# A change to a kernel

A Trainium2 kernel in raw Bass. Each change is traced through the code before it is run; then its result is given, and at the end why.

## The inputs

From the reference program:

~~~python
kernel_name = 'mk_conv_seq_d4_conv_nchw512_r2_d4b286'
~~~

The reference program's inputs, by name, type and shape:

~~~text
x: float32 [1, 256, 32, 32]
L0_conv_w_qkv: float32 [384, 256]
L0_conv_w_proj: float32 [256, 128]
L0_conv_b_proj: float32 [256]
L0_conv_pos_bias: float32 [1, 8, 16, 16]
L0_conv_gamma: float32 [256]
L0_conv_beta: float32 [256]
L1_conv_gn_gamma: float32 [256]
L1_conv_gn_beta: float32 [256]
L1_conv_wq: float32 [256, 256]
L1_conv_bq: float32 [256]
L1_conv_wk: float32 [256, 256]
L1_conv_bk: float32 [256]
L1_conv_wv: float32 [256, 256]
L1_conv_bv: float32 [256]
L1_conv_wo: float32 [256, 256]
L1_conv_bo: float32 [256]
L2_conv_gamma: float32 [256]
L2_conv_beta: float32 [256]
L2_conv_w_qkv: float32 [768, 256]
L2_conv_b_qkv: float32 [768]
L2_conv_w_proj: float32 [256, 256]
L2_conv_b_proj: float32 [256]
L3_conv_Wq: float32 [128, 256]
L3_conv_bq: float32 [128]
L3_conv_Wk: float32 [128, 256]
L3_conv_bk: float32 [128]
L3_conv_Wv: float32 [256, 256]
L3_conv_bv: float32 [256]
L3_conv_Ws: float32 [32, 256]
L3_conv_bs: float32 [32]
L3_conv_We: float32 [32, 256]
L3_conv_be: float32 [32]
~~~

## The kernel

This version passes the check below.

~~~python
from contextlib import ExitStack
import concourse.bass as bass
from concourse import mybir
F32 = mybir.dt.float32
F32R = mybir.dt.float32r
ALU = mybir.AluOpType
ACT = mybir.ActivationFunctionType
AX = mybir.AxisListType
P = 128
C = 256
KC = C // P
N = 1024
HALF = 512
NH = 8
TILES = N // P
DP = 32
LEAD = (14, 12, 12)
LAG = 2
STEPS = NH * TILES
E_BUFS = 4
LAYERS = 3
HEAD_DIM = (16, 32, 32)
POS_ROWS = 4
SPLIT_ROWS = tuple(3 * d + (POS_ROWS if d == 16 else 0) for d in HEAD_DIM)
SHIFT_ROW = P - 2
RING = 3
REC_PARTS = 8
NORM_GROUP = 8
EPS_LN = 1e-5
EPS_GN = (None, 1e5, 1e-5)
L3_COLS = 128 + 128 + 256 + 32
L3_DIM = 32
RES = 16
W_COLS = (3 * 128 + C, 4 * C, 4 * C)
def attention_chain(nc, x, w0, w1, w2, w3, pos_bias, cols, row3, out):
    ctx = ExitStack()
    with ctx:
        def sb(name, shape, dt=F32):
            return ctx.enter_context(nc.sbuf_tensor(name, shape, dt))
        def sem(name):
            return ctx.enter_context(nc.semaphore(name))
        X = sb("X", [P, KC, N])
        XN = sb("XN", [P, KC, N])
        q_full = sb("q_full", [P, 4, HALF])
        qH = sb("qH", [P, 2, N], F32R)
        qL = sb("qL", [P, 2, N], F32R)
        kH = sb("kH", [P, 2, N], F32R)
        kL = sb("kL", [P, 2, N], F32R)
        q_stack = sb("q_stack", [P, NH, N], F32R)
        k_stack = sb("k_stack", [P, NH, N], F32R)
        V = sb("V", [P, TILES, NH * DP])
        E = sb("E", [P, E_BUFS, N])
        ones = sb("ones", [P, P])
        att = sb("att", [P, KC, N])
        pv_sb = sb("pv_sb", [P, 2, HALF])
        den_sb = sb("den_sb", [P, 2, HALF])
        rec_sb = sb("rec_sb", [P, HALF])
        W = [sb(f"W{l}", [P, KC, W_COLS[l]]) for l in range(LAYERS)]
        W3 = sb("W3", [P, KC, L3_COLS + L3_DIM])
        col = sb("col", [P, 40])
        max16 = sb("max16", [P, 2, 2 * TILES])
        negmax = sb("negmax", [P, 2, TILES])
        mH = sb("mH", [TILES, 2, P], F32R)
        mL = sb("mL", [TILES, 2, P], F32R)
        ident = sb("ident", [P, P])
        group_avg = sb("group_avg", [P, P])
        chan_avg = sb("chan_avg", [P, P])
        gather = sb("gather", [P, P])
        sums_sb = sb("sums_sb", [P, HALF])
        stats = sb("stats", [P, KC, 2, 6])
        rstd8 = sb("rstd8", [P, 2, TILES])
        spare = sb("spare", [P, 2])
        mv = sb("mv", [P, KC, 2])
        gsmall = sb("gsmall", [P, 8, KC])
        qbias = sb("qbias", [P, 2])
        obias = sb("obias", [P, KC])
        eps = sb("eps", [P, 3])
        posH = sb("posH", [NH, N], F32R)
        posL = sb("posL", [NH, N], F32R)
        bias3 = sb("bias3", [P, L3_COLS])
        gate = sb("gate", [P, 4, TILES])
        energy = sb("energy", [P, 3, KC, L3_DIM])
        esum = sb("esum", [P, 3, KC])
        pos_v = E[0:NH, 1, 0:HALF].rearrange("p (y x) -> p y x", x=RES)
        pos_t = E[0:NH, 1, HALF:N].rearrange("p (y x) -> p y x", x=RES)
        pos_in = E[0:NH, 3, 0:RES * RES].rearrange("p (y x) -> p y x", x=RES)
        Ke = att[0:L3_DIM, 0, :]
        attT = att[0:L3_DIM, 1, 0:C]
        pos = att[0:NH, 0, :]
        QKV3 = E[:, :, :].rearrange("p a (b n) -> p (a b) n", n=HALF)
        QS3 = V[:, :, 0:L3_DIM]
        QK3 = V[:, :, P:2 * P]
        S = ctx.enter_context(nc.psum_tensor("S", [P, 2 * RING, HALF], F32))
        B = S[:, 0:RING, :]
        A = S[:, RING:2 * RING, :]
        PV = ctx.enter_context(nc.psum_tensor("PV", [P, HALF], F32))
        M = ctx.enter_context(nc.psum_tensor("M", [P, HALF], F32))
        B_PROJ, GAM, BET = [(0, 1), (12, 13), (24, 25)], [(2, 3), (14, 15), (26, 27)], [(4, 5), (16, 17), (28, 29)]
        BQ, BK, BV = [None, (6, 7), (18, 19)], [None, (8, 9), (20, 21)], [None, (10, 11), (22, 23)]
        BE = 30
        x_in, cols_in, w_in, w_v, pos_dma, row_in, out_dma = ([sem(f"x_in{i}") for i in range(2)], sem("cols_in"),
                                                         [sem(f"w_in{l}") for l in range(4)], sem("w_v"),
                                                         sem("pos_dma"), sem("row_in"), sem("out_dma"))
        const_set, ones_set, v_ones = sem("const_set"), sem("ones_set"), sem("v_ones")
        pool_chain, dve_chain, act_chain = sem("pool_chain"), sem("dve_chain"), sem("act_chain")
        pos_ready, pos_rows, one_rows_in, stacks_clear = sem("pos_ready"), sem("pos_rows"), sem("one_rows_in"), sem("stacks_clear")
        xn_ready = sem("xn_ready")
        qbias_set = sem("qbias_set")
        proj_done, proj_used = sem("proj_done"), sem("proj_used")
        high_ready, full_late = sem("high_ready"), sem("full_late")
        split_ready = sem("split_ready")
        stack_dma = [sem(f"stack_dma{h}") for h in range(NH)]
        a_done, a_used = sem("a_done"), sem("a_used")
        negmax_ready, rows_done, rows_used = sem("negmax_ready"), sem("rows_done"), sem("rows_used")
        shift_dma = [sem(f"shift_dma{i}") for i in range(2)]
        b_done, e_ready, pv_done, pv_used = sem("b_done"), sem("e_ready"), sem("pv_done"), sem("pv_used")
        sums_ready, gathered = sem("sums_ready"), sem("gathered")
        rec_ready, att_ready, att_tail = sem("rec_ready"), sem("att_ready"), sem("att_tail")
        out_done, x_ready = sem("out_done"), sem("x_ready")
        stats_in, stat_ready, stat_done = sem("stats_in"), sem("stat_ready"), sem("stat_done")
        sd_ready = sem("sd_ready")
        vb_done = sem("vb_done")
        ln_in, ln_done, sq_ready = sem("ln_in"), sem("ln_done"), sem("sq_ready")
        rstd_ready, ln_scaled, ln_out, eps_read = sem("rstd_ready"), sem("ln_scaled"), sem("ln_out"), sem("eps_read")
        t_done, t_used, qs_ready, en_done, gate_sums, max_ready = sem("t_done"), sem("t_used"), sem("qs_ready"), sem("en_done"), sem("gate_sums"), sem("max_ready")
        attn3, at_done, at_used, ke_done, ke_used, vo_done, fin_ready = (sem("attn3"), sem("at_done"), sem("at_used"),
            sem("ke_done"), sem("ke_used"), sem("vo_done"), sem("fin_ready"))
        UNITS = [[("q", 0, 0), ("q", 0, 1), ("k", 0, 0), ("k", 0, 1), ("v", 0, 4), ("v", 4, 4)]]
        for _ in range(2):
            UNITS.append([("q", 0, 0), ("q", 0, 1), ("k", 0, 0), ("k", 0, 1)] + [("v", t, 2) for t in (0, 2, 4, 6)]
                         + [("q", 1, 0), ("q", 1, 1), ("k", 1, 0), ("k", 1, 1)])
        UNIT0 = [sum(len(u) for u in UNITS[:l]) for l in range(LAYERS)]
        QK0 = [sum(sum(x[0] != "v" for x in u) for u in UNITS[:l]) for l in range(LAYERS)]
        def qk_index(l, n):
            return QK0[l] + sum(x[0] != "v" for x in UNITS[l][:n])
        LATE = [{}, {8: 8, 9: 9, 10: 10, 11: 11}, {8: 8, 9: 9, 10: 10, 11: 11}]
        STACK_DMAS = 6
        def stack_count(l):
            return 16 * STACK_DMAS * (l + 1)
        REC_LAYER = 3 * REC_PARTS + 3
        def rec_count(l, h):
            return l * REC_LAYER + (REC_PARTS * (h // 2 + 1) if h < 6 else 3 * REC_PARTS + (1 if h == 6 else 3))
        def score_unit(i):
            return i // (2 * TILES), i // 2 % TILES, i % 2
        ROWS_STEP = TILES // 2
        p0 = SPLIT_ROWS[0] - POS_ROWS
        UNIT_ORDER = (0, 2, 1, 3)
        QUARTER = HALF // 2
        block = ctx.enter_context(nc.Block())
        def head_source(l, h):
            return (0, 16 * h) if l == 0 else (h // 4, DP * (h % 4))
        def load_stack(eng, l, h, operands="qk"):
            c, p = head_source(l, h)
            rows = HEAD_DIM[l]
            for name in operands:
                stack, parts = (q_stack, (qH, qH, qL)) if name == "q" else (k_stack, (kH, kL, kH))
                for blk, src in enumerate(parts):
                    eng.dma_start(stack[rows * blk:rows * (blk + 1), h, :].bitcast(F32),
                                  src[p:p + rows, c, :].bitcast(F32)).then_inc(stack_dma[h], 16)
        @block.sync
        def _(sp):
            sp.dma_start(W[0][:, :, 0:2 * P], w0[:, :, 0:2 * P]).then_inc(w_in[0], 16)
            for half in range(2):
                sp.dma_start(X[:, :, HALF * half:HALF * (half + 1)],
                             x[:, :, HALF * half:HALF * (half + 1)].rearrange("c p n -> p c n")).then_inc(x_in[half], 16)
            sp.dma_start(W[0][:, :, 2 * P:], w0[:, :, 2 * P:]).then_inc(w_v, 16)
            sp.dma_start(W[1][:, :, :], w1).then_inc(w_in[1], 16)
            sp.dma_start(W[2][:, :, :], w2).then_inc(w_in[2], 16)
            sp.dma_start(W3[:, :, :], w3).then_inc(w_in[3], 16)
            sp.dma_start(bias3[:, :], row3.to_broadcast([P, L3_COLS])).then_inc(row_in, 16)
            for part, src in enumerate((posH, posL)):
                sp.wait_ge(pos_ready, part + 1)
                if part == 0:
                    sp.wait_ge(stacks_clear, 3)
                for dst, r in ((q_stack, p0 + 2 + part), (k_stack, p0 + part)):
                    sp.dma_start(dst[r:r + 1, :, :].bitcast(F32), src[:, :].bitcast(F32)).then_inc(pos_rows, 16)
            def shift_rows(l, h):
                n = l * NH + h
                sp.wait_ge(rows_used, 2 * (n + 1))
                for r, src in ((0, mH), (1, mL)):
                    row = SHIFT_ROW + r
                    sp.dma_start(q_stack[row:row + 1, h, :].bitcast(F32)
                                 .rearrange("o (t c) -> o t c", t=TILES),
                                 src[:, n % 2, :].bitcast(F32)).then_inc(shift_dma[n % 2], 16)
            for l in range(LAYERS):
                if l:
                    sp.wait_ge(b_done, 2 * STEPS * l)
                for part, name in enumerate("qk"):
                    sp.wait_ge(split_ready, QK0[l] + 2 * (part + 1))
                    load_stack(sp, l, 0, name)
                load_stack(sp, l, 1)
                for h in range(NH):
                    if h + 2 == 4 and l:
                        sp.wait_ge(split_ready, QK0[l] + 8)
                    if h + 2 < NH:
                        load_stack(sp, l, h + 2)
                    shift_rows(l, h)
            for n in range(4):
                sp.wait_ge(fin_ready, n + 1)
                sp.dma_start(out[n // 2, :, HALF * (n % 2):HALF * (n % 2 + 1)],
                             XN[:, n // 2, HALF * (n % 2):HALF * (n % 2 + 1)]).then_inc(out_dma, 16)
            sp.wait_ge(out_dma, 64)
        @block.gpsimd
        def _(pool):
            pool.dma_start(pos_in[:, :, :], pos_bias[0]).then_inc(pos_dma, 16)
            pool.memset(ones[:, :], 1.0).then_inc(ones_set, 1)
            pool.memset(k_stack[:, :, :].bitcast(F32), 0.0).then_inc(stacks_clear, 1)
            pool.memset(ident[:, :], 0.0).then_inc(pool_chain, 1)
            pool.memset(group_avg[:, :], 1.0 / NORM_GROUP).then_inc(pool_chain, 1)
            pool.memset(chan_avg[:, :], 1.0 / C).then_inc(const_set, 1)
            pool.memset(gather[:, :], 0.0).then_inc(pool_chain, 1)
            pool.memset(eps[:, 0:1], EPS_LN).then_inc(const_set, 1)
            pool.memset(eps[:, 1:2], EPS_GN[1]).then_inc(const_set, 1)
            pool.memset(eps[:, 2:3], EPS_GN[2]).then_inc(const_set, 1)
            pool.wait_ge(pool_chain, 3)
            pool.affine_select(out=ident[:, :], in_=ident[:, :], compare_op=ALU.not_equal, fill=1.0, base=0,
                               pattern=[[-1, P]], channel_multiplier=1).then_inc(const_set, 1)
            for par in range(2):
                for part in range(2):
                    out_cols = gather[:, 64 * part:64 * (part + 1)].rearrange("p (g j) -> p g j", j=DP)
                    pool.affine_select(out=out_cols, in_=out_cols, compare_op=ALU.not_equal, fill=1.0,
                                       base=-64 * par - DP // 2 * part, pattern=[[-DP, 2], [part - 1, DP]],
                                       channel_multiplier=1).then_inc(pool_chain, 1)
                if par == 0:
                    pool.wait_ge(pool_chain, 5)
            pool.memset(spare[:, 0:1], 0.0).then_inc(const_set, 1)
            ga = group_avg[:, :].rearrange("p (g j) -> p g j", j=NORM_GROUP)
            pool.affine_select(out=ga, in_=ga, compare_op=ALU.is_ge, fill=0.0, base=0,
                               pattern=[[-NORM_GROUP, P // NORM_GROUP], [0, NORM_GROUP]],
                               channel_multiplier=1).then_inc(pool_chain, 1)
            pool.wait_ge(pool_chain, 8)
            pool.affine_select(out=ga, in_=ga, compare_op=ALU.is_ge, fill=0.0, base=NORM_GROUP - 1,
                               pattern=[[NORM_GROUP, P // NORM_GROUP], [0, NORM_GROUP]],
                               channel_multiplier=-1).then_inc(const_set, 1)
            pool.memset(V[:, :, :], 1.0).then_inc(v_ones, 1)
            pool.wait_ge(stacks_clear, 3)
            for dst, r in ((q_stack, p0), (k_stack, p0 + 2), (k_stack, SHIFT_ROW)):
                pool.dma_start(dst[r:r + 2, :, :].bitcast(F32), ones[:, :]).then_inc(one_rows_in, 16)
            for l in range(LAYERS):
                for unit in LATE[l].values():
                    kind, c, half = UNITS[l][unit]
                    i, cols_ = qk_index(l, unit), slice(HALF * half, HALF * (half + 1))
                    pool.wait_ge(proj_used, UNIT0[l] + unit + 1)
                    pool.wait_ge(split_ready, i)
                    pool.tensor_tensor((qL if kind == "q" else kL)[:, c, cols_], q_full[:, i % 4, :],
                                       (qH if kind == "q" else kH)[:, c, cols_].bitcast(F32),
                                       ALU.subtract).then_inc(split_ready, 1)
                for h in range(NH):
                    n = l * NH + h
                    r = 64 * (h % 2)
                    last = h == NH - 1
                    if last:
                        pool.wait_ge(rec_ready, rec_count(l, h) - 1)
                    else:
                        pool.wait_ge(rec_ready, rec_count(l, h))
                    if h == 0 and l:
                        pool.wait_ge(out_done, 4 * l)
                    wide = QUARTER if last else HALF
                    for half in range(2):
                        src = slice(r + DP * half, r + DP * half + DP)
                        pool.tensor_tensor(att[DP * (h % 4):DP * (h % 4) + DP, h // 4, HALF * half:HALF * half + wide],
                                           pv_sb[src, h // 2 % 2, 0:wide], rec_sb[src, 0:wide], ALU.mult).then_inc(att_ready, 1)
        @block.scalar
        def _(act):
            act.dma_start(col[:, :], cols).then_inc(cols_in, 16)
            act.wait_ge(ones_set, 1)
            act.activation(q_stack[:, NH // 2:NH, :], ones[:, 0:1].to_broadcast([P, NH // 2 * N]).rearrange("p (h n) -> p h n", n=N),
                           ACT.Copy, scale=0.0).then_inc(stacks_clear, 1)
            chain = [0]
            def link(ins):
                chain[0] += 1
                ins.then_inc(act_chain, 1)
                act.wait_ge(act_chain, chain[0])
            def project_out(l, n):
                kind, c, half = UNITS[l][n]
                u = UNIT0[l] + n
                act.wait_ge(proj_done, u + 1)
                if kind == "v":
                    t, tiles = c, half
                    if l == 0:
                        act.activation(V[:, t:t + tiles, :].rearrange("p t (h d) -> p t h d", d=DP)[:, :, :, 0:16],
                                       B[:, u % RING, :].rearrange("p (t h d) -> p t h d", t=tiles, d=16),
                                       ACT.Copy).then_inc(proj_used, 1)
                    else:
                        act.activation(V[:, t:t + tiles, :], B[:, u % RING, :].rearrange("p (t d) -> p t d", t=tiles),
                                       ACT.Copy).then_inc(proj_used, 1)
                    return
                i = qk_index(l, n)
                high = (qH if kind == "q" else kH)[:, c, HALF * half:HALF * (half + 1)]
                scale = float(HEAD_DIM[l]) ** -0.5 if kind == "q" else 1.0
                bias = 0.0
                if l:
                    bias = qbias[:, c:c + 1] if kind == "q" else col[:, BK[l][c]:BK[l][c] + 1]
                if i >= 4:
                    act.wait_ge(split_ready, i - 3)
                late = n in LATE[l].values()
                first = act.activation(q_full[:, i % 4, :], B[:, u % RING, :], ACT.Identity, bias=bias, scale=scale)
                if late:
                    first.then_inc(full_late, 1)
                    act.activation(high, B[:, u % RING, :], ACT.Identity, bias=bias, scale=scale).then_inc(proj_used, 1)
                else:
                    first.then_inc(proj_used, 1)
            def probabilities(l, i):
                h, t, half = score_unit(i)
                g, v = l * STEPS + i // 2, 2 * l * STEPS + i
                if g >= E_BUFS and half == 0:
                    act.wait_ge(pv_done, g + 1 - E_BUFS)
                act.wait_ge(b_done, v + 1)
                act.activation(E[:, g % E_BUFS, HALF * half:HALF * (half + 1)], B[:, v % RING, :],
                               ACT.Exp).then_inc(e_ready, 1)
            def sums_out(h):
                act.wait_ge(pv_done, TILES * (h + 1))
                if h:
                    act.wait_ge(gathered, h)
                act.activation(sums_sb[:, :], PV[:, :], ACT.Copy).then_inc(sums_ready, 1)
            def pv_out(l, h):
                n = l * NH + h
                r = 64 * (h % 2)
                if l:
                    act.wait_ge(pv_done, TILES * (n + 1))
                else:
                    act.wait_ge(gathered, h + 1)
                bank = PV if l else M
                if n >= 4:
                    before = (l, h - 4) if h >= 4 else (l - 1, h + NH - 4)
                    act.wait_ge(rec_ready, rec_count(*before))
                    act.wait_ge(att_ready, 2 * (n - 3))
                if l and h == 3:
                    act.wait_ge(att_tail, 2 * l)
                slot = h // 2 % 2
                act.activation(den_sb[r:r + 64, slot, :], bank[64:128, :], ACT.Copy).then_inc(pv_used, 1)
                act.activation(pv_sb[r:r + 64, slot, :], bank[0:64, :], ACT.Copy).then_inc(pv_used, 1)
            for l in range(LAYERS):
                if l == 1:
                    for i, u in enumerate(UNIT_ORDER):
                        cs = slice(HALF * (u % 2), HALF * (u % 2 + 1))
                        act.wait_ge(ln_in, i + 1)
                        act.activation(XN[:, u // 2, cs], att[:, u // 2, cs], ACT.Square).then_inc(sq_ready, 1)
                    act.wait_ge(ln_done, 3)
                    act.activation(rstd8[:, 0, :], M[:, 8:8 + TILES], ACT.Sqrt, bias=eps[:, 0:1]).then_inc(sd_ready, 1)
                    for i, u in enumerate(UNIT_ORDER):
                        c, cs = u // 2, slice(HALF * (u % 2), HALF * (u % 2 + 1))
                        act.wait_ge(ln_scaled, i + 1)
                        act.activation(X[:, c, cs], X[:, c, cs], ACT.Identity, scale=col[:, GAM[0][c]:GAM[0][c] + 1],
                                       bias=col[:, BET[0][c]:BET[0][c] + 1]).then_inc(ln_out, 1)
                if l:
                    act.wait_ge(stat_done, 2 * l)
                    act.activation(gsmall[:, 4, :], M[:, 4:6], ACT.Sqrt,
                                   bias=eps[:, l:l + 1]).then_inc(sd_ready, 1)
                    act.activation(spare[:, 1:2], eps[:, 0:1], ACT.Exp).then_inc(eps_read, 1)
                    act.wait_ge(qbias_set, l)
                for n in range(len(UNITS[l])):
                    if l == 0 and n == 4:
                        act.wait_ge(v_ones, 1)
                    project_out(l, n)
                for s in range(0, STEPS, 2):
                    if s % TILES == 0 and s:
                        if l:
                            pv_out(l, s // TILES - 1)
                        else:
                            sums_out(s // TILES - 1)
                    for i in range(2 * s, 2 * s + 4):
                        probabilities(l, i)
                    if l == 0 and s % TILES == 2 and s > TILES:
                        pv_out(l, s // TILES - 1)
                if l == 0:
                    sums_out(NH - 1)
                pv_out(l, NH - 1)
                if l < 2:
                    if l == 0:
                        act.wait_ge(const_set, 7)
                    else:
                        act.wait_ge(eps_read, 2)
                    act.activation(spare[:, 0:1], eps[:, 0:1], ACT.Sqrt).then_inc(eps_read, 1)
            act.wait_ge(row_in, 16)
            for c in range(2):
                act.wait_ge(ke_done, c + 1)
                act.activation(Ke[:, HALF * c:HALF * (c + 1)], S[0:L3_DIM, 2 + 3 * c, :], ACT.Identity,
                               bias=col[0:L3_DIM, BE:BE + 1]).then_inc(ke_used, 1)
            act.wait_ge(gate_sums, TILES)
            act.activation(gate[:, 1, :], gate[:, 0, :], ACT.Exp, scale=-1.0 / 128).then_inc(sd_ready, 1)
            act.wait_ge(max_ready, 1)
            for c in range(KC):
                act.activation(energy[:, 0, c, :], M[:, L3_DIM * c:L3_DIM * (c + 1)], ACT.Exp,
                               bias=esum[:, 0, c:c + 1], accum_out=esum[:, 1, c:c + 1]).then_inc(sd_ready, 1)
        @block.vector
        def _(dve):
            chain = [0]
            def link(ins):
                chain[0] += 1
                ins.then_inc(dve_chain, 1)
                dve.wait_ge(dve_chain, chain[0])
            dve.memset(q_stack[:, 0:NH // 2, :].bitcast(F32), 0.0).then_inc(stacks_clear, 1)
            dve.wait_ge(pos_dma, 16)
            pv_rows = pos_v[:, :, :].rearrange("p (y two) x -> p y two x", two=2)
            tmp_rows = pos_t[:, :, :].rearrange("p (y two) x -> p y two x", two=2)
            link(dve.tensor_scalar(pos_t[:, 0:RES, :], pos_in[:, :, :], 0.25, None, ALU.mult))
            link(dve.tensor_scalar(pos_t[:, RES:2 * RES, :], pos_in[:, :, :], 0.75, None, ALU.mult))
            quarter, most = pos_t[:, 0:RES, :], pos_t[:, RES:2 * RES, :]
            link(dve.tensor_tensor(pv_rows[:, 1:RES, 0, :], most[:, 1:RES, :], quarter[:, 0:RES - 1, :], ALU.add))
            link(dve.tensor_tensor(pv_rows[:, 0:RES - 1, 1, :], most[:, 0:RES - 1, :], quarter[:, 1:RES, :], ALU.add))
            link(dve.tensor_copy(pv_rows[:, 0, 0, :], pos_in[:, 0, :]))
            link(dve.tensor_copy(pv_rows[:, RES - 1, 1, :], pos_in[:, RES - 1, :]))
            pos_x = pos.rearrange("p (y x two) -> p y x two", y=2 * RES, two=2)
            link(dve.tensor_scalar(pos_t[:, :, :], pos_v[:, :, :], 0.25, None, ALU.mult))
            link(dve.scalar_tensor_tensor(out=pos_x[:, :, 1:RES, 0], in0=pos_v[:, :, 1:RES], scalar=0.75,
                                          in1=pos_t[:, :, 0:RES - 1], op0=ALU.mult, op1=ALU.add))
            link(dve.scalar_tensor_tensor(out=pos_x[:, :, 0:RES - 1, 1], in0=pos_v[:, :, 0:RES - 1], scalar=0.75,
                                          in1=pos_t[:, :, 1:RES], op0=ALU.mult, op1=ALU.add))
            link(dve.tensor_copy(pos_x[:, :, 0, 0], pos_v[:, :, 0]))
            link(dve.tensor_copy(pos_x[:, :, RES - 1, 1], pos_v[:, :, RES - 1]))
            dve.tensor_copy(posH[:, :], pos).then_inc(pos_ready, 1)
            dve.wait_ge(pos_ready, 1)
            dve.tensor_tensor(posL[:, :], pos, posH[:, :].bitcast(F32), ALU.subtract).then_inc(pos_ready, 1)
            dve.wait_ge(cols_in, 16)
            def split(l, n):
                kind, c, half = UNITS[l][n]
                i = qk_index(l, n)
                cols_ = slice(HALF * half, HALF * (half + 1))
                dve.wait_ge(proj_used, UNIT0[l] + n + 1)
                if n not in LATE[l].values():
                    dve.tensor_copy((qH if kind == "q" else kH)[:, c, cols_], q_full[:, i % 4, :]).then_inc(high_ready, 1)
                    dve.wait_ge(high_ready, 4 * l + n + 1)
                dve.tensor_tensor((qL if kind == "q" else kL)[:, c, cols_], q_full[:, i % 4, :],
                                  (qH if kind == "q" else kH)[:, c, cols_].bitcast(F32),
                                  ALU.subtract).then_inc(split_ready, 1)
            def maxima(l, i):
                h, t, half = score_unit(i)
                n, u = l * NH + h, 2 * l * STEPS + i
                dve.wait_ge(a_done, u + 1)
                if t == 0 and half == 0 and n >= 2:
                    dve.wait_ge(negmax_ready, n - 1)
                dve.tensor_reduce(max16[:, n % 2, half * TILES + t:half * TILES + t + 1],
                                  A[:, u % RING, :], AX.X, ALU.max, negate=True).then_inc(a_used, 1)
                if t == TILES - 1 and half == 1:
                    dve.wait_ge(a_used, u + 1)
                    if n >= 2:
                        dve.wait_ge(rows_done, n - 1)
                    dve.tensor_tensor(negmax[:, n % 2, :], max16[:, n % 2, 0:TILES],
                                      max16[:, n % 2, TILES:2 * TILES], ALU.min).then_inc(negmax_ready, 1)
            def max_rows(l, h):
                n = l * NH + h
                dve.wait_ge(rows_done, n + 1)
                if n >= 2:
                    dve.wait_ge(shift_dma[n % 2], 32 * (n // 2))
                dve.tensor_copy(mH[:, n % 2, :], M[0:TILES, 0:P]).then_inc(rows_used, 1)
                dve.wait_ge(rows_used, 2 * n + 1)
                dve.tensor_tensor(mL[:, n % 2, :], M[0:TILES, 0:P], mH[:, n % 2, :].bitcast(F32),
                                  ALU.subtract).then_inc(rows_used, 1)
            def reciprocals(l, pair, part):
                n = l * NH + 2 * pair
                if part == 0:
                    dve.wait_ge(pv_used, 2 * (n + 2))
                    dve.wait_ge(att_ready, 2 * n)
                    if l and pair == 0:
                        dve.wait_ge(att_tail, 2 * l)
                cs = slice(HALF // REC_PARTS * part, HALF // REC_PARTS * (part + 1))
                dve.reciprocal(rec_sb[:, cs], den_sb[:, pair % 2, cs]).then_inc(rec_ready, 1)
            def last_heads(l):
                n = l * NH + NH - 2
                dve.wait_ge(pv_used, 2 * (n + 1))
                dve.wait_ge(att_ready, 2 * (n - 1))
                dve.reciprocal(rec_sb[0:64, :], den_sb[0:64, 1, :]).then_inc(rec_ready, 1)
                dve.wait_ge(pv_used, 2 * (n + 2))
                dve.wait_ge(att_ready, 2 * n)
                for part in range(2):
                    cs = slice(QUARTER * part, QUARTER * (part + 1))
                    dve.reciprocal(rec_sb[64:128, cs], den_sb[64:128, 1, cs]).then_inc(rec_ready, 1)
                dve.wait_ge(rec_ready, REC_LAYER * (l + 1))
                for half in range(2):
                    src = slice(64 + DP * half, 64 + DP * half + DP)
                    dve.tensor_tensor(att[P - DP:P, KC - 1, HALF * half + QUARTER:HALF * (half + 1)],
                                      pv_sb[src, 1, QUARTER:HALF], rec_sb[src, QUARTER:HALF],
                                      ALU.mult).then_inc(att_tail, 1)
            def group_norm(l):
                g = gsmall
                dve.tensor_scalar(qbias[:, :], col[:, BQ[l][0]:BQ[l][1] + 1], float(HEAD_DIM[l]) ** -0.5, None,
                                  ALU.mult).then_inc(qbias_set, 1)
                dve.wait_ge(qbias_set, l)
                dve.wait_ge(stats_in, 4 * l)
                for c in range(KC):
                    dve.bn_aggr(mv[:, c, :], stats[:, c, :, :].rearrange("p a b -> p (a b)")).then_inc(stat_ready, 1)
                dve.wait_ge(stat_ready, 3 * l - 1)
                dve.wait_ge(stat_done, 2 * l - 1)
                link(dve.tensor_tensor(g[:, 1, :], mv[:, :, 0], M[:, 2:4], ALU.subtract))
                link(dve.tensor_tensor(g[:, 2, :], g[:, 1, :], g[:, 1, :], ALU.mult))
                dve.tensor_tensor(g[:, 3, :], g[:, 2, :], mv[:, :, 1], ALU.add).then_inc(stat_ready, 1)
                dve.wait_ge(sd_ready, l + 1)
                link(dve.reciprocal(g[:, 5, :], g[:, 4, :]))
                link(dve.tensor_tensor(g[:, 5, :], g[:, 5, :], col[:, GAM[l][0]:GAM[l][1] + 1], ALU.mult))
                link(dve.tensor_tensor(g[:, 6, :], g[:, 5, :], M[:, 2:4], ALU.mult))
                link(dve.tensor_tensor(g[:, 6, :], col[:, BET[l][0]:BET[l][1] + 1], g[:, 6, :], ALU.subtract))
                for u in UNIT_ORDER:
                    c, cs = u // 2, slice(HALF * (u % 2), HALF * (u % 2 + 1))
                    dve.tensor_scalar(XN[:, c, cs], X[:, c, cs], g[:, 5, c:c + 1], g[:, 6, c:c + 1],
                                      ALU.mult, ALU.add).then_inc(xn_ready, 1)
            def unit_stats(u):
                dve.bn_stats(stats[:, u // 2, u % 2, :],
                             X[:, u // 2, HALF * (u % 2):HALF * (u % 2 + 1)]).then_inc(stats_in, 1)
            for l in range(LAYERS):
                if l:
                    group_norm(l)
                n_units = len(UNITS[l])
                late = set(LATE[l].values())
                for n in range(n_units):
                    if UNITS[l][n][0] != "v" and n not in late:
                        split(l, n)
                for a in range(0, LEAD[l], 2):
                    for i in range(2 * a, 2 * a + 4):
                        maxima(l, i)
                    if a + 2 == TILES:
                        max_rows(l, 0)
                for s in range(0, STEPS, 2):
                    for i in range(2 * (s + LEAD[l]), min(2 * (s + LEAD[l]) + 4, 2 * STEPS)):
                        maxima(l, i)
                    if s % TILES == ROWS_STEP and s // TILES + 1 < NH:
                        max_rows(l, s // TILES + 1)
                    for s1 in (s, s + 1):
                        after = s1 - LAG - (3 if l == 0 else 1)
                        pair, part = after // (2 * TILES) - 1, after % (2 * TILES)
                        if 0 <= pair and part < REC_PARTS:
                            reciprocals(l, pair, part)
                last_heads(l)
                if l == 0:
                    link(dve.tensor_copy(obias[:, :], col[:, B_PROJ[0][0]:B_PROJ[0][1] + 1]))
                else:
                    dve.wait_ge(vb_done, l)
                    link(dve.tensor_tensor(obias[:, :], M[:, 0:2], col[:, B_PROJ[l][0]:B_PROJ[l][1] + 1], ALU.add))
                for i, u in enumerate(UNIT_ORDER):
                    c, half = u // 2, u % 2
                    cs = slice(HALF * half, HALF * (half + 1))
                    dve.wait_ge(out_done, 4 * l + i + 1)
                    dve.scalar_tensor_tensor(out=X[:, c, cs], in0=S[:, u, :], scalar=obias[:, c:c + 1],
                                             in1=X[:, c, cs], op0=ALU.add, op1=ALU.add).then_inc(x_ready, 1)
                    if l == 1 and i:
                        dve.wait_ge(x_ready, 4 * l + i)
                        unit_stats(UNIT_ORDER[i - 1])
                dve.wait_ge(x_ready, 4 * (l + 1))
                if l == 1:
                    unit_stats(UNIT_ORDER[3])
                if l == 0:
                    for i, u in enumerate(UNIT_ORDER):
                        c, half = u // 2, u % 2
                        cs = slice(HALF * half, HALF * (half + 1))
                        dve.wait_ge(ln_done, half + 1)
                        dve.tensor_tensor(att[:, c, cs], X[:, c, cs], S[:, 4 + half, :], ALU.subtract).then_inc(ln_in, 1)
                    dve.wait_ge(sd_ready, 1)
                    dve.reciprocal(rstd8[:, 1, :], rstd8[:, 0, :]).then_inc(rstd_ready, 1)
                    dve.wait_ge(ln_in, 4)
                    for i, u in enumerate(UNIT_ORDER):
                        c, half = u // 2, u % 2
                        cs = slice(HALF * half, HALF * (half + 1))
                        dve.wait_ge(ln_done, 4 + half)
                        dve.tensor_tensor(X[:, c, cs], att[:, c, cs], B[:, half, :], ALU.mult).then_inc(ln_scaled, 1)
                        if i >= 2:
                            dve.wait_ge(ln_out, i - 1)
                            unit_stats(UNIT_ORDER[i - 2])
                    for i in (2, 3):
                        dve.wait_ge(ln_out, i + 1)
                        unit_stats(UNIT_ORDER[i])
            dve.wait_ge(row_in, 16)
            for t in range(TILES):
                b = t % 2
                dve.wait_ge(t_done, t + 1)
                dve.tensor_tensor(QKV3[:, t, :], B[:, b, :], bias3[:, 0:HALF], ALU.add).then_inc(dve_chain, 1)
                chain[0] += 1
                dve.tensor_tensor(QS3[:, t, :], A[:, b, 0:L3_DIM], bias3[:, HALF:L3_COLS],
                                  ALU.add).then_inc(t_used, 1)
                dve.wait_ge(dve_chain, chain[0])
                link(dve.tensor_tensor(QK3[:, t, :], QKV3[:, t, 0:P], QKV3[:, t, P:2 * P], ALU.mult))
                dve.tensor_reduce(gate[:, 0, t:t + 1], QK3[:, t, :], AX.X, ALU.add).then_inc(gate_sums, 1)
            dve.wait_ge(sd_ready, 4)
            link(dve.tensor_scalar(gate[:, 2, :], gate[:, 1, :], 1.0, None, ALU.add))
            link(dve.reciprocal(gate[:, 3, :], gate[:, 2, :]))
            for t in range(TILES):
                dve.tensor_scalar(QS3[:, t, :], QS3[:, t, :], gate[:, 3, t:t + 1], None,
                                  ALU.mult).then_inc(qs_ready, 1)
            dve.wait_ge(en_done, 1)
            dve.tensor_reduce(esum[:, 0, :], M[:, 0:KC * L3_DIM].rearrange("p (c d) -> p c d", c=KC), AX.X, ALU.max,
                              negate=True).then_inc(max_ready, 1)
            dve.wait_ge(sd_ready, 6)
            link(dve.reciprocal(esum[:, 2, :], esum[:, 1, :]))
            for c in range(KC):
                dve.tensor_scalar(energy[:, 1, c, :], energy[:, 0, c, :], esum[:, 2, c:c + 1], None,
                                  ALU.mult).then_inc(attn3, 1)
            dve.wait_ge(at_done, 1)
            dve.tensor_copy(attT[:, :], M[0:L3_DIM, 0:C]).then_inc(at_used, 1)
            for u in range(4):
                c, half = u // 2, u % 2
                cs = slice(HALF * half, HALF * (half + 1))
                dve.wait_ge(vo_done, u + 1)
                dve.tensor_tensor(XN[:, c, cs], S[:, u, :], X[:, c, cs], ALU.add).then_inc(fin_ready, 1)
        @block.tensor
        def _(pe):
            def keep_warm(n):
                for _ in range(n):
                    pe.matmul(PV[:, 0:P], ones[:, :], ones[:, :], start=True, stop=True)
            def projection(l, n, chunks=range(KC)):
                kind, c, half = UNITS[l][n]
                u = UNIT0[l] + n
                src = X if l == 0 else XN
                if n >= RING and 0 in chunks:
                    pe.wait_ge(proj_used, u - RING + 1)
                if kind == "v":
                    t, tiles = c, half
                    wide = HALF // tiles
                    for j in range(tiles):
                        for kc in range(KC):
                            mm = pe.matmul(B[:, u % RING, wide * j:wide * (j + 1)],
                                           src[:, kc, P * (t + j):P * (t + j + 1)],
                                           W[l][:, kc, 2 * wide:3 * wide], start=(kc == 0), stop=(kc == KC - 1))
                else:
                    wide = P if l == 0 else C
                    off = (0 if kind == "q" else wide) + P * c
                    for kc in chunks:
                        mm = pe.matmul(B[:, u % RING, :], W[l][:, kc, off:off + P],
                                       src[:, kc, HALF * half:HALF * (half + 1)],
                                       start=(kc == 0), stop=(kc == KC - 1))
                if KC - 1 in chunks:
                    mm.then_inc(proj_done, 1)
            def scores_for_max(l, i):
                h, t, half = score_unit(i)
                u = 2 * l * STEPS + i
                if t == 0 and half == 0:
                    pe.wait_ge(stack_dma[h], stack_count(l))
                if u >= RING:
                    pe.wait_ge(a_used, u - RING + 1)
                pe.matmul(A[:, u % RING, :], q_stack[0:SHIFT_ROW, h, P * t:P * (t + 1)],
                          k_stack[0:SHIFT_ROW, h, HALF * half:HALF * (half + 1)],
                          start=True, stop=True).then_inc(a_done, 1)
            def transpose_max(l, h):
                n = l * NH + h
                pe.wait_ge(negmax_ready, n + 1)
                if n:
                    pe.wait_ge(rows_used, 2 * n)
                if l == 0 and h >= 2:
                    pe.wait_ge(pv_used, 2 * (h - 1))
                pe.transpose(M[0:TILES, 0:P], negmax[:, n % 2, :], ident[:, :]).then_inc(rows_done, 1)
            def scores(l, i):
                h, t, half = score_unit(i)
                v = 2 * l * STEPS + i
                if t == 0 and half == 0:
                    n = l * NH + h
                    pe.wait_ge(shift_dma[n % 2], 32 * (n // 2 + 1))
                if v >= RING:
                    pe.wait_ge(e_ready, v - RING + 1)
                pe.matmul(B[:, v % RING, :], k_stack[:, h, P * t:P * (t + 1)],
                          q_stack[:, h, HALF * half:HALF * (half + 1)],
                          start=True, stop=True).then_inc(b_done, 1)
            def values(l, s):
                g, h, t = l * STEPS + s, s // TILES, s % TILES
                if t == 0 and h + l:
                    if l == 0:
                        pe.wait_ge(sums_ready, h)
                    else:
                        pe.wait_ge(pv_used, 2 * (l * NH + h))
                if l == 0:
                    pe.wait_ge(e_ready, 2 * (g + 2))
                    for r in range(4):
                        tile, half = r // 2, r % 2
                        mm = pe.matmul(PV[DP * r:DP * (r + 1), :], V[:, t + tile, DP * h:DP * (h + 1)],
                                       E[:, (g + tile) % E_BUFS, HALF * half:HALF * (half + 1)],
                                       start=(t == 0), stop=(t == TILES - 2))
                    mm.then_inc(pv_done, 2)
                    return
                for tile in range(2):
                    pe.wait_ge(e_ready, 2 * (g + tile + 1))
                    for r in range(4):
                        half = r % 2
                        mm = pe.matmul(PV[DP * r:DP * (r + 1), :],
                                       ones[:, 0:DP] if r // 2 else V[:, t + tile, DP * h:DP * (h + 1)],
                                       E[:, (g + tile) % E_BUFS, HALF * half:HALF * (half + 1)],
                                       start=(t + tile == 0), stop=(t + tile == TILES - 1))
                    mm.then_inc(pv_done, 1)
            def gather_sums(h):
                pe.wait_ge(sums_ready, h + 1)
                pe.wait_ge(rows_used, 2 * min(h + 2, NH))
                if h:
                    pe.wait_ge(pv_used, 2 * h)
                pe.matmul(M[:, :], gather[:, :], sums_sb[:, :], start=True, stop=True).then_inc(gathered, 1)
            pe.wait_ge(ones_set, 1)
            keep_warm(18)
            for l in range(LAYERS):
                pe.wait_ge(w_in[l], 16)
                if l == 0:
                    pe.wait_ge(x_in[0], 16)
                else:
                    keep_warm(14)
                    pe.wait_ge(stat_ready, 3 * l - 1)
                    pe.matmul(M[:, 2:4], group_avg[:, :], mv[:, :, 0], start=True, stop=True).then_inc(stat_done, 1)
                    keep_warm(3)
                    pe.wait_ge(stat_ready, 3 * l)
                    pe.matmul(M[:, 4:6], group_avg[:, :], gsmall[:, 3, :], start=True, stop=True).then_inc(stat_done, 1)
                    keep_warm(6)
                    pe.wait_ge(xn_ready, 4 * (l - 1) + 2)
                late = set(LATE[l].values())
                for n in range(len(UNITS[l])):
                    if n == 1:
                        if l:
                            pe.wait_ge(xn_ready, 4 * l)
                        else:
                            pe.wait_ge(x_in[1], 16)
                    if n == 4 and l == 0:
                        pe.wait_ge(w_v, 16)
                    if n not in late:
                        projection(l, n)
                if l == 0:
                    keep_warm(12)
                    pe.wait_ge(const_set, 7)
                    pe.wait_ge(one_rows_in, 48)
                    pe.wait_ge(pos_rows, 16 * 4)
                for a in range(0, LEAD[l], 2):
                    for i in range(2 * a, 2 * a + 4):
                        scores_for_max(l, i)
                        tile = i // 2
                        if i % 2 and tile + 1 in LATE[l]:
                            projection(l, LATE[l][tile + 1], (0,))
                        if i % 2 and tile in LATE[l]:
                            projection(l, LATE[l][tile], (1,))
                    if a + 2 == TILES:
                        transpose_max(l, 0)
                pe.wait_ge(proj_used, UNIT0[l] + len(UNITS[l]))
                for s in range(0, STEPS, 2):
                    if s >= LAG and l:
                        values(l, s - LAG)
                    if s % TILES == ROWS_STEP and s // TILES + 1 < NH:
                        transpose_max(l, s // TILES + 1)
                    if l == 0 and s % TILES == 2 and s > TILES:
                        gather_sums(s // TILES - 1)
                    for i in range(2 * s, 2 * s + 4):
                        if i + 2 * LEAD[l] < 2 * STEPS:
                            scores_for_max(l, i + 2 * LEAD[l])
                        scores(l, i)
                        if l == 0 and i % 4 == 1 and s >= LAG:
                            values(l, s - LAG)
                values(l, STEPS - LAG)
                if l == 0:
                    gather_sums(NH - 1)
                wo = (W_COLS[l] - C)
                if l:
                    for c in range(KC):
                        for kc in range(KC):
                            mm = pe.matmul(M[:, c:c + 1], W[l][:, kc, wo + P * c:wo + P * (c + 1)],
                                           col[:, BV[l][kc]:BV[l][kc] + 1], start=(kc == 0), stop=(kc == KC - 1))
                    mm.then_inc(vb_done, 1)
                pe.wait_ge(e_ready, 2 * STEPS * (l + 1))
                pe.wait_ge(a_used, 2 * STEPS * (l + 1))
                for kc in range(KC):
                    pe.wait_ge(att_ready, 2 * (l * NH + 4 * (kc + 1)))
                    if kc == KC - 1:
                        pe.wait_ge(att_tail, 2 * (l + 1))
                    for u in UNIT_ORDER:
                        c, half = u // 2, u % 2
                        mm = pe.matmul(S[:, u, :], W[l][:, kc, wo + P * c:wo + P * (c + 1)],
                                       att[:, kc, HALF * half:HALF * (half + 1)], start=(kc == 0), stop=(kc == KC - 1))
                        if kc == KC - 1:
                            mm.then_inc(out_done, 1)
                if l == 0:
                    for half in range(2):
                        pe.wait_ge(x_ready, 2 * (half + 1))
                        for kc in range(KC):
                            mm = pe.matmul(S[:, 4 + half, :], chan_avg[:, :], X[:, kc, HALF * half:HALF * (half + 1)],
                                           start=(kc == 0), stop=(kc == KC - 1))
                        mm.then_inc(ln_done, 1)
                    for t in range(TILES):
                        if t % 4 == 0:
                            pe.wait_ge(sq_ready, 2 + 2 * (t // 4))
                        for kc in range(KC):
                            mm = pe.matmul(M[:, 8 + t:9 + t], XN[:, kc, P * t:P * (t + 1)], chan_avg[:, 0:1],
                                           start=(kc == 0), stop=(kc == KC - 1))
                    mm.then_inc(ln_done, 1)
                    pe.wait_ge(rstd_ready, 1)
                    for t in range(TILES):
                        mm = pe.matmul(B[:, t // 4, P * (t % 4):P * (t % 4 + 1)],
                                       rstd8[:, 1, t:t + 1].to_broadcast([P, P]), ident[:, :], start=True, stop=True)
                        if t % 4 == 3:
                            mm.then_inc(ln_done, 1)
            pe.wait_ge(w_in[3], 16)
            pe.wait_ge(x_ready, 4 * LAYERS)
            for c in range(2):
                for kc in range(KC):
                    mm = pe.matmul(S[0:L3_DIM, 2 + 3 * c, :], W3[:, kc, L3_COLS:L3_COLS + L3_DIM],
                                   X[:, kc, HALF * c:HALF * (c + 1)], start=(kc == 0), stop=(kc == KC - 1))
                mm.then_inc(ke_done, 1)
            for t in range(TILES):
                b = t % 2
                if t >= 2:
                    pe.wait_ge(t_used, t - 1)
                for kc in range(KC):
                    pe.matmul(B[:, b, :], X[:, kc, P * t:P * (t + 1)], W3[:, kc, 0:HALF],
                              start=(kc == 0), stop=(kc == KC - 1))
                for kc in range(KC):
                    mm = pe.matmul(A[:, b, 0:L3_DIM], X[:, kc, P * t:P * (t + 1)], W3[:, kc, HALF:L3_COLS],
                                   start=(kc == 0), stop=(kc == KC - 1))
                mm.then_inc(t_done, 1)
            for c in range(KC):
                for t in range(TILES):
                    if c == 0:
                        pe.wait_ge(qs_ready, t + 1)
                    mm = pe.matmul(M[:, L3_DIM * c:L3_DIM * (c + 1)], QKV3[:, t, 256 + P * c:256 + P * (c + 1)],
                                   QS3[:, t, :], start=(t == 0), stop=(t == TILES - 1))
            mm.then_inc(en_done, 1)
            for c in range(KC):
                pe.wait_ge(attn3, c + 1)
                mm = pe.transpose(M[0:L3_DIM, P * c:P * (c + 1)], energy[:, 1, c, :], ident[:, :])
            mm.then_inc(at_done, 1)
            pe.wait_ge(at_used, 1)
            pe.wait_ge(ke_used, 2)
            for u in range(4):
                c, half = u // 2, u % 2
                pe.matmul(S[:, u, :], attT[:, P * c:P * (c + 1)], Ke[:, HALF * half:HALF * (half + 1)],
                          start=True, stop=True).then_inc(vo_done, 1)
def kernel(**inputs):
    import numpy as np
    from concourse import bacc
    from concourse.bass_utils import run_bass_kernel_spmd
    g = {k: np.ascontiguousarray(v) for k, v in inputs.items()}
    def chunks(w):
        return np.ascontiguousarray(w.reshape(KC, P, -1).transpose(1, 0, 2))
    wp0 = np.zeros((NH, DP, C), np.float32)
    wp0[:, 0:16] = g["L0_conv_w_proj"].T.reshape(NH, 16, C)
    w0 = chunks(np.concatenate([g["L0_conv_w_qkv"].T, wp0.reshape(NH * DP, C)], 1))
    w1 = chunks(np.concatenate([g[f"L1_conv_w{n}"].T for n in "qkvo"], 1))
    w2 = chunks(np.concatenate([g["L2_conv_w_qkv"].T, g["L2_conv_w_proj"].T], 1))
    w3 = chunks(np.concatenate([g[f"L3_conv_W{n}"].T for n in "qkvse"], 1))
    vectors = [g["L0_conv_b_proj"], g["L0_conv_gamma"], g["L0_conv_beta"],
               g["L1_conv_bq"], g["L1_conv_bk"], g["L1_conv_bv"],
               g["L1_conv_bo"], g["L1_conv_gn_gamma"], g["L1_conv_gn_beta"],
               g["L2_conv_b_qkv"][0:C], g["L2_conv_b_qkv"][C:2 * C], g["L2_conv_b_qkv"][2 * C:],
               g["L2_conv_b_proj"], g["L2_conv_gamma"], g["L2_conv_beta"]]
    cols = np.zeros((P, 40), np.float32)
    for i, v in enumerate(vectors):
        cols[:, 2 * i:2 * i + 2] = v.reshape(KC, P).T
    cols[0:L3_DIM, 30] = g["L3_conv_be"]
    row3 = np.concatenate([g[f"L3_conv_b{n}"] for n in "qkvs"])[None, :]
    arrays = {"x_in_dram": g["x"].reshape(KC, P, N), "w0_dram": w0, "w1_dram": w1, "w2_dram": w2, "w3_dram": w3,
              "pos_dram": g["L0_conv_pos_bias"], "cols_dram": cols, "row3_dram": row3}
    nc = bacc.Bacc("TRN2", target_bir_lowering=False, num_devices=1)
    args = [nc.dram_tensor(n, a.shape, mybir.dt.from_np(a.dtype), kind="ExternalInput").ap() for n, a in arrays.items()]
    out = nc.dram_tensor("out_dram", (KC, P, N), F32, kind="ExternalOutput").ap()
    attention_chain(nc, *args, out)
    r = run_bass_kernel_spmd(nc, [arrays], core_ids=[0])
    return r.results[0]["out_dram"].reshape(1, C, 32, 32)
~~~

## The check

Each version is built for the chip and then run in the instruction-level simulator with its race detector on. The run must end, and the outputs must be finite and agree with the reference within bounds. A version can fail by a data race, a semaphore race, a deadlock, NaN or inf, wrong values, a read of memory that it has not written, or a refusal by the build. The simulator fills memory that was never written with NaN and refuses most reads of bytes that still belong to an earlier tile.

## Change 1, to the kernel above

~~~diff
--- before.py
+++ after.py
@@ -14,7 +14,7 @@
 NH = 8
 TILES = N // P
 DP = 32
-LEAD = (14, 12, 12)
+LEAD = (16, 12, 12)
 LAG = 2
 STEPS = NH * TILES
 E_BUFS = 4
@@ -142,7 +142,7 @@
             return l * REC_LAYER + (REC_PARTS * (h // 2 + 1) if h < 6 else 3 * REC_PARTS + (1 if h == 6 else 3))
         def score_unit(i):
             return i // (2 * TILES), i // 2 % TILES, i % 2
-        ROWS_STEP = TILES // 2
+        ROWS_STEP = (2, 4, 4)
         p0 = SPLIT_ROWS[0] - POS_ROWS
         UNIT_ORDER = (0, 2, 1, 3)
         QUARTER = HALF // 2
@@ -361,7 +361,7 @@
                             sums_out(s // TILES - 1)
                     for i in range(2 * s, 2 * s + 4):
                         probabilities(l, i)
-                    if l == 0 and s % TILES == 2 and s > TILES:
+                    if l == 0 and s % TILES == 4 and s > TILES:
                         pv_out(l, s // TILES - 1)
                 if l == 0:
                     sums_out(NH - 1)
@@ -513,10 +513,10 @@
                 for s in range(0, STEPS, 2):
                     for i in range(2 * (s + LEAD[l]), min(2 * (s + LEAD[l]) + 4, 2 * STEPS)):
                         maxima(l, i)
-                    if s % TILES == ROWS_STEP and s // TILES + 1 < NH:
+                    if s % TILES == ROWS_STEP[l] and s // TILES + 1 < NH:
                         max_rows(l, s // TILES + 1)
                     for s1 in (s, s + 1):
-                        after = s1 - LAG - (3 if l == 0 else 1)
+                        after = s1 - LAG - (5 if l == 0 else 1)
                         pair, part = after // (2 * TILES) - 1, after % (2 * TILES)
                         if 0 <= pair and part < REC_PARTS:
                             reciprocals(l, pair, part)
@@ -723,16 +723,16 @@
                 for s in range(0, STEPS, 2):
                     if s >= LAG and l:
                         values(l, s - LAG)
-                    if s % TILES == ROWS_STEP and s // TILES + 1 < NH:
+                    if s % TILES == ROWS_STEP[l] and s // TILES + 1 < NH:
                         transpose_max(l, s // TILES + 1)
-                    if l == 0 and s % TILES == 2 and s > TILES:
-                        gather_sums(s // TILES - 1)
                     for i in range(2 * s, 2 * s + 4):
                         if i + 2 * LEAD[l] < 2 * STEPS:
                             scores_for_max(l, i + 2 * LEAD[l])
                         scores(l, i)
                         if l == 0 and i % 4 == 1 and s >= LAG:
                             values(l, s - LAG)
+                            if s % TILES == 2 and s > TILES:
+                                gather_sums(s // TILES - 1)
                 values(l, STEPS - LAG)
                 if l == 0:
                     gather_sums(NH - 1)
~~~

### Trace

1. The diff in order.
   - `LEAD` for layer 0 goes from 14 to 16: loops of `scores_for_max` and `maxima`, ring `A`, buffers `max16` and `negmax`.
   - `ROWS_STEP` goes from 4 to `(2, 4, 4)`: the step of `transpose_max` on PE and of `max_rows` on DVE, bank `M`, semaphores `rows_done` and `rows_used`.
   - ACT: the layer 0 `pv_out` moves from `s % TILES == 2` to 4: bank `M`, `den_sb`, `pv_sb`, `pv_used`.
   - DVE: the delay of `reciprocals` in layer 0 goes from 3 to 5: `rec_sb`, `rec_ready`.
   - PE: `gather_sums` moves from ahead of the step's scores to just after `values(l, s - LAG)` within the step: bank `M`, `gathered`.

2. `LEAD` 16, first trips. The prologue `range(0, 16, 2)` covers tiles 0 to 15, heads 0 and 1. `if a + 2 == TILES` fires at a = 6, after tiles 6 and 7 are issued, so `transpose_max(0, 0)` has its maxima. At s = 0 the lead tiles are 16 and 17, head 2, which wait for `stack_dma[2]` at 96. SP issues `load_stack(sp, 0, 2)` before `shift_rows(0, 0)`, so that load does not depend on later PE work. At the end, `i + 2 * LEAD[l] < 2 * STEPS` becomes i + 32 < 128; PE stops at i = 95, and DVE's `min(...)` limit stops at 128. Both cover units 0 to 127. The counts agree.

3. Does the longer lead overwrite `negmax` or `max16` before their readers finish? Head 2 writes `max16` slot 0 from s = 0, after `wait_ge(negmax_ready, 1)`, which head 0's `tensor_tensor` meets. Its last tile, 23, falls at s = 6; there `negmax[:, 0, :]` is written after `rows_done` reaches 1, from the prologue transpose. Head 1 uses slot 1. The `A` ring still has `wait_ge(a_used, u - RING + 1)`. This closes.

4. Are the maxima complete when the transpose is moved to remainder 2? At s = 2 PE calls `transpose_max(0, 1)`, which needs `negmax_ready` 2, so tiles through 15. The prologue issued these. It also needs `rows_used` 2, from `max_rows(0, 0)` in DVE's prologue. No `pv_used` wait applies, as h = 1. DVE's `max_rows(0, 1)` at s = 2 raises `rows_used` to 4, after maxima of tiles 18 and 19, which PE issues in step 2 behind the transpose; nothing in those needs `rows_used` 4. At s = 10 the call is `transpose_max(0, 2)`: `negmax_ready` 3 comes from tile 23, handled at DVE's s = 6. Those two waits close for h = 2, but the function has a third.

5. The third wait is `if l == 0 and h >= 2: pe.wait_ge(pv_used, 2 * (h - 1))`. For h = 2 it asks for `pv_used` at 2. The only increments of `pv_used` are the two in `pv_out`, so 2 needs all of `pv_out(0, 0)` on ACT. Can that call finish while PE stands at s = 10, before this transpose?

6. `pv_out(0, 0)` for l = 0 begins with `act.wait_ge(gathered, h + 1)`, thus `gathered` at 1. The only increment of `gathered` is on the matmul in `gather_sums`. In layer 0 the loop calls it under `l == 0 and i % 4 == 1 and s >= LAG`, then `s % TILES == 2 and s > TILES`. At s = 2, `s > TILES` is false. The first trip that passes is s = 10, with argument 10 // 8 - 1 = 0, at i = 21. In the PE stream of step 10 the order is now `transpose_max(0, 2)`, units i = 20 and 21, `values(0, 8)`, then `gather_sums(0)`.

7. PE therefore stops at `wait_ge(pv_used, 2)` with the matmul that would lead to that value behind it in its own stream. The Trainium skill's big-picture page says each engine has its own instruction stream and program counter and synchronizes through semaphores. Its TensorE page allows only LDWEIGHTS to be pulled ahead of in-flight matmuls, and says matmuls stay in program order. So `gather_sums(0)` cannot pass the blocked transpose.

8. A second edge closes the same cycle. ACT now calls `pv_out(0, 0)` at s = 12, after `probabilities` for units 24 to 27. Those wait for `b_done` 25 and above, while PE at s = 10 has issued only units 0 to 19. ACT stops in its s = 10 `probabilities` at unit 20, `b_done` 21. Thus ACT cannot even arrive at `pv_out`.

9. Comparison with the old order as a check on the count: transposes came at s = 4, 12, 20, and `gather_sums(0)` came at s = 10 with `pv_out(0, 0)` on ACT after step 10's units. Hence the wait for 2 at s = 12 was met by earlier PE work. The wait's constant, `2 * (h - 1)`, was sized to that order; the new step 10 puts the wait first.

10. Do PE and ACT get as far as s = 10 without a failure? At s = 8, `sums_out(0)` on ACT waits for `pv_done` 8. PE's `values(0, 6)` comes at i = 17 of step 8 and waits for `e_ready` 16, from ACT's s = 6. Scores for i = 16 and 17 wait for `e_ready` 14 and 15. This runs, and `sums_ready` reaches 1. `shift_rows(0, 1)` needs `rows_used` 4, met at step 4's finding for s = 2, so head 1's scores at s = 8 start. Writes of `M` before s = 10 are only transposes of heads 0 and 1, each ordered with DVE's reads through `rows_done` and `rows_used`. No unordered access appears.

11. The remaining hunks: DVE's first `reciprocals` for pair 0 would come at after = 16, so s1 = 23, past the stop. ACT's guard is reached at s = 12, also past it. GpSimd waits on `rec_ready` 8, which never comes. DVE stops at tile 26's `a_done`, issued by PE only after the blocked transpose.

12. Weighing: the cycle is PE `pv_used` 2 → ACT `pv_out(0, 0)` → `gathered` 1 → PE `gather_sums(0)`, which lies later on PE. It does not depend on timing, and no earlier race or unwritten read was found. The forecast is a deadlock in layer 0 at step 10.

Verdict before the run: it deadlocks (chance of passing: 2 in 100).

### Result

The version deadlocked.

~~~text
DeadlockException: Deadlock detected!
simulate(): machine quiescent with 33 timeline(s) still parked — deadlock:
  core 0 I-106: parked on SemWait { wait: SyncWait { sync_type: semaphore, id: 140, ant_name: Some("rows_used"), wait_mode: sem_ge_imm, wait_value: Some(6), wait_reg: None }, receive_overhead_ns: 0 }
  core 0 I-1829: parked on SemWait { wait: SyncWait { sync_type: semaphore, id: 136, ant_name: Some("a_done"), wait_mode: sem_ge_imm, wait_value: Some(53), wait_reg: None }, receive_overhead_ns: 7 }
  core 0 I-3285: parked on SemWait { wait: SyncWait { sync_type: semaphore, id: 146, ant_name: Some("pv_used"), wait_mode: sem_ge_imm, wait_value: Some(2), wait_reg: None }, receive_overhead_ns: 29 }
[cut]
~~~

## Trying a fix

Steps 5 to 8 found this: PE's `pv_used` 2 is the blocked transpose, `rows_used` 6 is SP waiting for head 2, and `a_done` 53 is unit 52. The transpose must await `pv_out(0, h - 3)`; the gather must then await head h + 2's rows, past that step's scores.

~~~diff
--- before.py
+++ after.py
@@ -634,6 +634,6 @@
                 if n:
                     pe.wait_ge(rows_used, 2 * n)
-                if l == 0 and h >= 2:
-                    pe.wait_ge(pv_used, 2 * (h - 1))
+                if l == 0 and h >= 3:
+                    pe.wait_ge(pv_used, 2 * (h - 2))
                 pe.transpose(M[0:TILES, 0:P], negmax[:, n % 2, :], ident[:, :]).then_inc(rows_done, 1)
             def scores(l, i):
@@ -675,5 +675,5 @@
             def gather_sums(h):
                 pe.wait_ge(sums_ready, h + 1)
-                pe.wait_ge(rows_used, 2 * min(h + 2, NH))
+                pe.wait_ge(rows_used, 2 * min(h + 3, NH))
                 if h:
                     pe.wait_ge(pv_used, 2 * h)
@@ -732,6 +732,6 @@
                         if l == 0 and i % 4 == 1 and s >= LAG:
                             values(l, s - LAG)
-                            if s % TILES == 2 and s > TILES:
-                                gather_sums(s // TILES - 1)
+                    if l == 0 and s % TILES == 2 and s > TILES:
+                        gather_sums(s // TILES - 1)
                 values(l, STEPS - LAG)
                 if l == 0:
~~~

Each transpose now waits only for the copy of the last gather ahead of it. Each gather waits for rows that DVE takes after four maxima, all issued before the moved call, so neither wait closes a cycle. Bank `M` stays ordered both ways. The delayed reciprocals of pair 2 end at step 62, inside the loop. The remaining risk is a missed ordering in the longer lead, which the deadlock may have hidden. Chance of passing: 91 in 100.

The patched version passed the check.

The run confirms that the deadlock is gone and no race is flagged; the patched version was not run on a chip. It cures the fault and gives up the gather's place directly after `values`: in the loop it now follows the step's fourth unit. The place "past that step's scores" is not forced: with `max_rows` ahead of the step's maxima on DVE in layer 0, the rows would not depend on that step's scores, and the gather could stay directly after `values`. The "four maxima" stand ahead of the awaited rows in their step only for gathers 0 to 4; gathers 5 to 7 wait for head 7's rows, which DVE takes at s = 50, where no maxima are left. Against "waits only", transposes also wait for `negmax_ready` and, after the first, `rows_used`. No hunk was run alone.

## Why change 1 failed

A wait on PE must be met by work that does not lie behind it in PE's own stream, since, by the Trainium skill's TensorE page, matmuls stay in program order. The rule's use here comes from the code. Before the change, the transpose of head 2 stood at s = 12, and `gather_sums(0)` at s = 10 was already ahead of it on PE. A chip would hang too (not run).

The trace in hindsight. Steps 5 to 8 decided it and hold: the transpose asks for a value whose source lies behind it on PE, and ACT cannot reach its part either. The result settles that the run gets as far as that transpose, which step 10 argued by counts. The trace stopped at the deadlock and left the gather's own count unexamined: `2 * min(h + 2, NH)` no longer covers the head h + 2 transpose, now ahead of the gather in `M`. The patched version passed with that count raised too.

To carry over. When a wait on an engine is moved earlier, or an instruction of the same engine that feeds it later, list both in that engine's program order for the first trip that waits, and follow the semaphore through the other engines back to it. Then recount each wait that guards the shared bank for the new order.
